# A change to a kernel

A Trainium2 kernel in Tile for eight cores. Each change is traced through the code before it is run; then its result is given, and at the end why.

## The inputs

From the reference program:

~~~python
kernel_name = 'mk_adaln_ffn_d1_seqx_r2_a36507'
~~~

The reference program's inputs, by name, type and shape, before any split over the cores:

~~~text
x: bfloat16 [4, 1024, 1024]
fside_BxSxS_0: bfloat16 [4, 1024, 1024]
cond_512: bfloat16 [4, 256]
L0_cond_w: bfloat16 [1024]
L0_cond_u: bfloat16 [1024]
L0_ffn_weight: bfloat16 [1024, 1024]
L0_ffn_bias: bfloat16 [1024]
~~~

## The kernel

This version passes the check below.

~~~python
from concourse import mybir, bass
from concourse.libnrt import PhysicalAddress, logical_to_physical_core_id, get_dma_mask_from_physical
from concourse.masks import make_identity
AF = mybir.ActivationFunctionType
OP = mybir.AluOpType
AX = mybir.AxisListType
ET = mybir.EngineType
BF = mybir.dt.bfloat16
F32 = mybir.dt.float32
CORES = ("core_a", "core_b", "hbm")
NB = 4
ORDER = """
Ta0 c1 cpe kca0 cw cs Tb0 c2 eka0 ce va0 kcb0 vb0 c3 ekb0 T1
wsg id0a0 v1 sl0 id0b0 sd0a0 wred kc1 X0 ekva0 c4 euk0 id10 ekvb0 wd X1
wpe0 sd0b0 c5 ek1 in00 wpe1 cu sd10 c7 xb02 ekm1 c6 wcp1 cde0 sn00 wcp0
eukve0 wbc in10 lne0 sn10 cdo0 rqe0 eukvo0 id01 lno0 euk1 id11 ekv1 rqo0 sd01 cne0
tabS cno0 sd11 xb10 in01 sig0 nmo0 in11 X2 xb00 nme0 sig1 a2a0 X3 sig2 sn01
xb01 T2 sig3 g10 eukvo1 g00 cde1 v2 cdo1 kc2 xb13 f0a0 tabE sn11 eukve1 aek2
f0b0 xb11 ek2 f1a0 o00 id02 lne1 snd00 sd02 f1b0 lno1 rqe1 o10 cne1 ekv2 rqo1
nme1 cno1 nmo1 sl2 T3 snd10 a2a1 id12 euk2 in02 eukve2 in12 sd12 v3 kc3 cde2
aek3 g01 cdo2 sn02 ek3 g11 f0a1 sn12 id03 lne2 id13 eukvo2 f0b1 lno2 rqe2 cne2
sd03 ekv3 rqo2 o01 cno2 nme2 sl3 snd01 f1a1 nmo2 f1b1 a2a2 euk3 sd13 in03 eukve3
o11 in13 snd11 cde3 sn03 cdo3 lne3 g02 sn13 lno3 g12 f0a2 rqo3 rqe3 cne3 eukvo3
nme3 f0b2 xb12 cno3 o02 snd02 nmo3 f1a2 a2a3 f1b2 xb03 o12 g03 snd12 g13 f0a3
f0b3 o0x3 o0y3 f1a3 snd0x3 snd0y3 f1b3 o1x3 o1y3 snd1x3 snd1y3
""".split()
GATE = 'VGGV'
WCOPY = 'S'
EKV_POOL = '123'
EUK = 'dass'
INJ_DVE = '23'
C4 = 'G'
WRED = 'S'
WSG = 'V'
E30 = 10686474581524.463
def input_shard_spec():
    return {
        "x": (None, CORES, None),
        "fside_BxSxS_0": (None, None, CORES),
        "L0_cond_w": (CORES,),
        "L0_cond_u": (CORES,),
        "L0_ffn_weight": (CORES, None),
    }
def kernel(tc, ins, outs):
    nc = tc.nc
    V, S, G, T, SP = nc.vector, nc.scalar, nc.gpsimd, nc.tensor, nc.sync
    x, kv, cond = ins["x"], ins["fside_BxSxS_0"], ins["cond_512"]
    w, u = ins["L0_cond_w"], ins["L0_cond_u"]
    wt, bias = ins["L0_ffn_weight"], ins["L0_ffn_bias"]
    out = outs[0]
    groups = [list(range(8))]
    with (
        tc.sbuf_pool(name="const", bufs=1) as cp,
        tc.sbuf_pool(name="work", bufs=2) as wp,
        tc.psum_pool(name="ptr", bufs=2) as ptr,
        tc.psum_pool(name="pu", bufs=2) as pu,
        tc.psum_pool(name="pf", bufs=2) as pf,
        tc.psum_pool(name="po", bufs=2) as po,
    ):
        wall = cp.tile([128, 8, 1024], BF, name="wall")
        arecv = [cp.tile([128, 8, 128], BF, name=f"arecv{b}") for b in range(NB)]
        pieces = [
            [(i * n, n) for i in range(1024 // n)] for n in (512, 512, 512, 256)
        ]
        orecv = [
            [cp.tile([128, 7, n], BF, name=f"orecv{b}_{lo}") for lo, n in pieces[b]] for b in range(NB)
        ]
        kload0 = [cp.tile([128, 4, 128], BF, name=f"kload0{h}") for h in range(2)]
        kload = [None] + [cp.tile([128, 8, 128], BF, name=f"kload{b}") for b in range(1, NB)]
        xrow = [cp.tile([128, 1024], BF, name=f"xrow{b}") for b in range(NB)]
        wsb = cp.tile([128, 1024], BF, name="wsb")
        condr = cp.tile([NB, 256], BF, name="condr")
        wu = cp.tile([128, 2], BF, name="wu")
        biasb = cp.tile([128, 1024], BF, name="biasb")
        def load_k0(h):
            SP.dma_start(out=kload0[h][:], in_=kv[0, h * 512 : (h + 1) * 512].rearrange("(p j) c -> p j c", j=4))
        def load_k(b):
            SP.dma_start(out=kload[b][:], in_=kv[b].rearrange("(p j) c -> p j c", j=8))
        with tc.manual_schedule(engines={ET.SP}):
            load_k0(0)
            SP.dma_start(out=condr[:], in_=cond[:, :])
            load_k0(1)
            SP.dma_start(out=wu[:, 0:1], in_=w[:].rearrange("(c o) -> c o", o=1))
            SP.dma_start(out=wu[:, 1:2], in_=u[:].rearrange("(c o) -> c o", o=1))
            load_k(1)
            SP.dma_start(out=wsb[:], in_=wt[:, :])
            for b in range(NB):
                SP.dma_start(out=xrow[b][:], in_=x[b])
            SP.dma_start(out=biasb[:], in_=bias[:].rearrange("(o f) -> o f", o=1).broadcast_to([128, 1024]))
            load_k(2)
            load_k(3)
        pid = SP.partition_id()
        ident = cp.tile([128, 128], BF, name="ident")
        make_identity(nc, ident[:])
        def small(name, n=NB, p=128):
            return cp.tile([p, n], F32, name=name)
        ones, sums, sdiag = small("ones", 128, NB), small("sums", 1, NB), small("sdiag", NB, NB)
        tf, dec, dec2, fac, lnfac, cap, lnf, lna = (small(n) for n in ("tf", "dec", "dec2", "fac", "lnfac", "cap", "lnf", "lna"))
        half1, slackb, uf, eu, kcap, ew, e1, tiny, thirty, lnhalf, asum, al2 = (
            small(n, 1) for n in ("half1", "slackb", "uf", "eu", "kcap", "ew", "e1", "tiny", "thirty", "lnhalf", "asum", "al2")
        )
        diag = [cp.tile([128, 128], BF, name=f"diag{b}") for b in range(NB)]
        sgn = cp.tile([128, 1024], BF, name="sgn")
        wdiag = cp.tile([128, 128], BF, name="wdiag")
        wmine = cp.tile([128, 1024], BF, name="wmine")
        sig = [cp.tile([128, 8, 128], BF, name=f"sig{b}") for b in range(NB)]
        dummy = cp.tile([128, 512], BF, name="dummy")
        xb = [[cp.tile([128, 512], F32, name=f"xb{b}{h}") for h in range(2)] for b in range(NB)]
        aek = {}
        for b in map(int, INJ_DVE):
            aek[b] = [cp.tile([128, 513], BF, name=f"aek{b}{e}") for e in range(2)]
            G.memset(aek[b][0][:, 512:513], 0.0)
            G.memset(aek[b][1][:, 0:1], 0.0)
        st = [dict() for _ in range(NB)]
        g = {}
        ops = {}
        with (
            tc.collective(
                replica_groups=groups,
                shared_outs=[wall[:]] + [t[:] for t in arecv] + [t[:] for ts in orecv for t in ts],
                sems=1 + NB + sum(len(p) for p in pieces),
            ) as cc,
            tc.manual_schedule(engines={ET.Activation, ET.PE, ET.DVE, ET.Pool, ET.SP}),
        ):
            sw, sa, so = cc.sems[0], cc.sems[1 : 1 + NB], cc.sems[1 + NB :]
            def warm(n):
                ps = po.tile([128, 512], F32, name="pout")
                for _ in range(n):
                    T.matmul(ps[:], dummy[:, 0:128], dummy[:], start=True, stop=True)
            def c1():
                V.tensor_reduce(sums[:], condr[:], AX.X, OP.add)
                V.tensor_scalar(sdiag[:], ident[0:NB, 0:NB], sums[:, 0:1], None, OP.mult)
            def cpe():
                g["pc"] = pu.tile([128, NB], F32, name="pc", tag="u")
                T.matmul(g["pc"][:], ones[:], sdiag[:], start=True, stop=True)
            def cw():
                S.activation(ew[:], wu[:, 0:1], AF.Exp)
                S.activation(e1[:], ew[:], AF.Exp, scale=-1.0, bias=lnhalf[:, 0:1])
            def c2():
                V.tensor_scalar(tf[:], g["pc"][:], -1.0, 80.0, OP.mult, OP.min)
            def ce():
                S.activation(tf[:], tf[:], AF.Exp)
            def c3():
                V.tensor_scalar(tf[:], tf[:], 1.0, None, OP.add)
                V.reciprocal(tf[:], tf[:])
                V.tensor_scalar(dec[:], tf[:], 1.0, e1[:, 0:1], OP.add, OP.mult)
                V.tensor_scalar(diag[0][:], ident[:], dec[:, 0:1], None, OP.mult)
                V.tensor_tensor(dec2[:], dec[:], dec[:], OP.mult)
            def cs():
                V.tensor_copy(uf[:], wu[:, 1:2])
                V.tensor_scalar(slackb[:], uf[:], -1.0, 30.0, OP.mult, OP.add)
                V.tensor_scalar(kcap[:], slackb[:], 30.0, 88.0, OP.max, OP.min)
            def cu():
                S.activation(eu[:], uf[:], AF.Exp)
            def c4():
                eng = G if C4 == "G" else V
                eng.tensor_scalar(fac[:], tf[:], 0.2, 0.8, OP.mult, OP.add)
                eng.tensor_scalar(cap[:], fac[:], 1e8, None, OP.mult)
                for b in range(1, NB):
                    eng.tensor_scalar(diag[b][:], ident[:], dec[:, b : b + 1], None, OP.mult)
            def c7():
                S.activation(lnf[:], tf[:], AF.Ln, scale=0.5, bias=half1[:, 0:1])
            def c6():
                V.tensor_scalar(lna[:], lnf[:], ew[:, 0:1], None, OP.subtract)
            def c5():
                S.activation(lnfac[:], fac[:], AF.Ln)
            def wred():
                if WRED == "S":
                    S.activation(wmine[:], wsb[:], AF.Abs, accum_out=asum[:, 0:1])
                else:
                    V.tensor_reduce(asum[:], wsb[:], AX.X, OP.add, apply_absolute_value=True)
            def wsg():
                (G if WSG == "G" else V).tensor_scalar(sgn[:], wsb[:], 0.0, 0.5, OP.is_ge, OP.subtract)
            def wd():
                V.tensor_scalar(al2[:], asum[:], 2.0 / 1024.0, None, OP.mult)
                V.tensor_scalar(wdiag[:], ident[:], al2[:, 0:1], None, OP.mult)
            def wpe(h):
                g[h] = po.tile([128, 512], F32, name="pout")
                for i in range(4):
                    cb = h * 4 + i
                    T.matmul(g[h][:, i * 128 : (i + 1) * 128], sgn[:, cb * 128 : (cb + 1) * 128], wdiag[:], start=True, stop=True)
            def wcp(h):
                cols = slice(h * 512, (h + 1) * 512)
                if WCOPY == "S":
                    S.activation(wmine[:, cols], g[h][:], AF.Copy)
                else:
                    V.tensor_copy(wmine[:, cols], g[h][:])
            def wbc():
                inc = cc.remote_dma_broadcast_einops(wall[:], wmine[:], remote_sem=sw, repeat="R p f -> S p R f")
                cc.wait_inc(sw, inc, acquire=[wall[:]])
            def sig_t(b):
                pt = ptr.tile([128, 8, 128], BF, name="pt")
                for j in range(8):
                    T.transpose(pt[:, j, :], xrow[b][:, j * 128 : (j + 1) * 128], ident[:])
                st[b]["sigt"] = pt
            def sigmoid(b):
                S.activation(sig[b][:], st[b]["sigt"][:], AF.Sigmoid)
            def interleave(t):
                return t.rearrange("c e (p j) -> c e j p", j=2)
            def t0(h):
                pt = st[0][f"pt{h}"] = ptr.tile([128, 2, 2, 128], BF, name="pt")
                for j in range(4):
                    T.transpose(pt[:, j % 2, j // 2, :], kload0[h][:, j, :], ident[:])
            def kc0(h):
                kc = st[0][f"kc{h}"] = cp.tile([128, 2, 256], BF, name=f"kc0{h}")
                V.tensor_scalar(interleave(kc[:]), st[0][f"pt{h}"][:], 30.0, None, OP.min)
            def v0(h):
                if h == 0:
                    st[0]["v"] = wp.tile([128, 2, 512], BF, name="v", bufs=3)
                S.activation(interleave(st[0]["v"][:, :, 256 * h : 256 * h + 256]), st[0][f"pt{h}"][:], AF.Copy)
            def ek0(h):
                ek = st[0][f"ek{h}"] = cp.tile([128, 2, 256], BF, name=f"ek0{h}")
                S.activation(ek[:], st[0][f"kc{h}"][:], AF.Exp)
            def ekv0(h):
                if h == 0:
                    st[0]["ekv"] = wp.tile([128, 2, 512], BF, name="ekv")
                cols = slice(256 * h, 256 * h + 256)
                V.tensor_tensor(st[0]["ekv"][:, :, cols], st[0][f"ek{h}"][:], st[0]["v"][:, :, cols], OP.mult)
            def id00(h):
                ea, eb = st[0]["ek0"], st[0].get("ek1")
                up = st[0][f"ud0{h}"] = pu.tile([128, 512], F32, name="up", tag="u")
                cur = ea if h == 0 else eb
                T.matmul(up[:, 0:256], ident[:], cur[:, 0, :], start=True, stop=False)
                if h == 1:
                    T.matmul(up[:, 0:1], diag[0][:], ea[:, 1, 255:256], start=False, stop=False)
                T.matmul(up[:, 1:256], diag[0][:], cur[:, 1, 0:255], start=False, stop=True)
            def sd00(h):
                a2 = dec2[:, 0:1].broadcast_to([128, 256])
                if h == 0:
                    st[0]["rd0"] = wp.tile([128, 512], BF, name="rd0")
                res = st[0]["rd0"]
                cols = slice(256 * h, 256 * h + 256)
                V.tensor_tensor_scan(
                    res[:, cols], a2, st[0][f"ud0{h}"][:, 0:256], 0.0 if h == 0 else res[:, 255:256], OP.mult, OP.add
                )
            def id10():
                ea, eb = st[0]["ek0"], st[0]["ek1"]
                up = st[0]["ud1"] = pu.tile([128, 512], F32, name="up", tag="u")
                T.matmul(up[:, 0:256], ident[:], ea[:, 1, :], start=True, stop=False)
                T.matmul(up[:, 256:512], ident[:], eb[:, 1, :], start=False, stop=False)
                T.matmul(up[:, 0:255], diag[0][:], ea[:, 0, 1:256], start=False, stop=False)
                T.matmul(up[:, 255:511], diag[0][:], eb[:, 0, :], start=False, stop=True)
            def front_t(b):
                pt = ptr.tile([128, 2, 4, 128], BF, name="pt")
                for j in range(8):
                    T.transpose(pt[:, j % 2, j // 2, :], kload[b][:, j, :], ident[:])
                st[b]["pt"] = pt
            def front_v(b):
                v = wp.tile([128, 2, 512], BF, name="v", bufs=3)
                S.activation(v[:].rearrange("c e (p j) -> c e j p", j=4), st[b]["pt"][:], AF.Copy)
                st[b]["v"] = v
            def front_kc(b):
                st[b]["kc"] = wp.tile([128, 2, 512], BF, name="kc")
                V.tensor_scalar(st[b]["kc"][:], st[b]["v"][:], kcap[:, 0:1] if EUK[b] == "a" else 30.0, None, OP.min)
            def front_ek(b):
                st[b]["ek"] = st[b]["E"] = wp.tile([128, 2, 512], BF, name="E")
                S.activation(st[b]["ek"][:], st[b]["kc"][:], AF.Exp)
            def front_ekm(b):
                st[b]["ek"] = wp.tile([128, 2, 512], BF, name="ekm", bufs=1)
                V.tensor_scalar(st[b]["ek"][:], st[b]["E"][:], E30, None, OP.min)
            def front_aek(b):
                S.activation(aek[b][0][:, 0:512], st[b]["kc"][:, 0, :], AF.Exp, bias=lna[:, b : b + 1])
                S.activation(aek[b][1][:, 1:513], st[b]["kc"][:, 1, :], AF.Exp, bias=lna[:, b : b + 1])
            def front_ekv(b):
                st[b]["ekv"] = wp.tile([128, 2, 512], BF, name="ekv")
                eng = G if str(b) in EKV_POOL else V
                eng.tensor_tensor(st[b]["ekv"][:], st[b]["ek"][:], st[b]["v"][:], OP.mult)
            def front_sl(b):
                st[b]["sl"] = wp.tile([128, 2, 512], F32, name="slack", bufs=1)
                if EUK[b] == "d":
                    V.tensor_scalar(st[b]["sl"][:], st[b]["v"][:], uf[:, 0:1], 30.0, OP.add, OP.min)
                else:
                    S.activation(st[b]["sl"][:], st[b]["v"][:], AF.Relu, scale=-1.0, bias=slackb[:, 0:1])
            def front_euk(b):
                st[b]["euk"] = wp.tile([128, 2, 512], BF, name="euk")
                if EUK[b] == "a":
                    V.tensor_scalar(st[b]["euk"][:], st[b]["E"][:], eu[:, 0:1], E30, OP.mult, OP.min)
                elif EUK[b] == "d":
                    S.activation(st[b]["euk"][:], st[b]["sl"][:], AF.Exp)
                else:
                    S.activation(st[b]["euk"][:], st[b]["sl"][:], AF.Exp, scale=-1.0, bias=thirty[:, 0:1])
            def front_eukv(b, e):
                st[b][f"eukv{e}"] = wp.tile([128, 512], BF, name=f"eukv{e}")
                G.tensor_tensor(st[b][f"eukv{e}"][:], st[b]["euk"][:, e, :], st[b]["v"][:, e, :], OP.mult)
            SRC = {"d": "ek", "n": "ekv"}
            def inject(b, nm, back):
                if b == 0 and nm == "d":
                    return id10()
                d, src = diag[b][:], st[b][SRC[nm]]
                if nm == "d" and b in aek:
                    up = st[b][f"u{nm}{back}"] = wp.tile([128, 512], BF, name=f"ub{back}")
                    if back:
                        V.tensor_tensor(up[:], src[:, 1, :], aek[b][0][:, 1:513], OP.add)
                    else:
                        V.tensor_tensor(up[:], src[:, 0, :], aek[b][1][:, 0:512], OP.add)
                    return
                up = pu.tile([128, 512], F32, name="up", tag="u")
                if not back:
                    T.matmul(up[:], ident[:], src[:, 0, :], start=True, stop=False)
                    T.matmul(up[:, 1:512], d, src[:, 1, 0:511], start=False, stop=True)
                else:
                    T.matmul(up[:], ident[:], src[:, 1, :], start=True, stop=False)
                    T.matmul(up[:, 0:511], d, src[:, 0, 1:512], start=False, stop=True)
                st[b][f"u{nm}{back}"] = up
            def scan(b, nm, back):
                a2 = dec2[:, b : b + 1].broadcast_to([128, 512])
                up = st[b][f"u{nm}{back}"]
                res = wp.tile([128, 512], BF, name=f"r{nm}{back}")
                if not back:
                    V.tensor_tensor_scan(res[:], a2, up[:], 0.0, OP.mult, OP.add)
                else:
                    V.tensor_tensor_scan(res[:, ::-1], a2, up[:, ::-1], 0.0, OP.mult, OP.add)
                st[b][f"r{nm}{back}"] = res
            def combine(b, nm, e):
                d = diag[b][:]
                ctr = st[b]["euk"][:, e, :] if nm == "d" else st[b][f"eukv{e}"][:]
                fe, bo = st[b][f"r{nm}0"], st[b][f"r{nm}1"]
                ps = pf.tile([128, 512], F32, name="ps", tag="f")
                T.matmul(ps[:], ident[:], ctr, start=True, stop=False)
                T.matmul(ps[:], d if e else ident[:], fe[:], start=False, stop=False)
                T.matmul(ps[:], ident[:] if e else d, bo[:], start=False, stop=True)
                st[b][f"c{nm}{e}"] = ps
            def ln(b, e):
                st[b][f"ln{e}"] = wp.tile([128, 512], F32, name=f"ln{e}", bufs=1)
                S.activation(st[b][f"ln{e}"][:], st[b][f"cd{e}"][:], AF.Ln, bias=tiny[:, 0:1])
            def rq(b, e):
                st[b][f"rq{e}"] = wp.tile([128, 512], BF, name=f"rq{e}")
                S.activation(st[b][f"rq{e}"][:], st[b][f"ln{e}"][:], AF.Exp, scale=-1.0, bias=lnfac[:, b : b + 1])
            def num(b, e):
                if "at" not in st[b]:
                    st[b]["at"] = wp.tile([128, 8, 128], BF, name="at")
                atv = st[b]["at"][:].rearrange("c s q -> c (s q)").rearrange("c (m e) -> c e m", e=2)
                V.scalar_tensor_tensor(atv[:, e, :], st[b][f"rq{e}"][:], cap[:, b : b + 1], st[b][f"cn{e}"][:], OP.min, OP.mult)
            def a2a(b):
                inc = cc.remote_dma_broadcast_einops(arecv[b][:], st[b]["at"][:], remote_sem=sa[b], rearrange="R p S q -> S p R q")
                cc.wait_inc(sa[b], inc, acquire=[arecv[b][:]])
            def xbias(b, h):
                cols = slice(h * 512, (h + 1) * 512)
                G.tensor_tensor(xb[b][h][:], xrow[b][:, cols], biasb[:, cols], OP.add)
            def gate(b, h):
                st[b][f"am{h}"] = wp.tile([128, 4, 128], BF, name=f"am{h}")
                blk = slice(4 * h, 4 * h + 4)
                eng = V if GATE[b] == "V" else G
                eng.tensor_tensor(st[b][f"am{h}"][:], arecv[b][:, blk, :], sig[b][:, blk, :], OP.mult)
            def ffn(b, h, part):
                if part == 0:
                    st[b][f"po{h}"] = po.tile([128, 512], F32, name="pout")
                for r in range(4 * part, 4 * part + 4):
                    T.matmul(
                        st[b][f"po{h}"][:],
                        st[b][f"am{part}"][:, r % 4, :],
                        wall[:, 4 * h : 4 * h + 4, r * 128 : (r + 1) * 128],
                        start=r == 0,
                        stop=r == 7,
                    )
            def ffn_out(b, i):
                lo, n = pieces[b][i]
                h, c = lo // 512, lo % 512
                ob = st[b][f"ob{i}"] = wp.tile([128, n], BF, name=f"ob{i}_{n}", bufs=n // 256)
                V.tensor_tensor(ob[:], st[b][f"po{h}"][:, c : c + n], xb[b][h][:, c : c + n], OP.add)
            def send(b, i):
                lo, n = pieces[b][i]
                sem, ob, dst_t = so[sum(len(p) for p in pieces[:b]) + i], st[b][f"ob{i}"], orecv[b][i]
                for arm in tc.SwitchCoreId([ET.Pool], n=128):
                    rank = arm.logical % 8
                    base = arm.logical - rank
                    node = arm.node_id_4
                    if rank == 0:
                        inc = 0
                        for k in range(1, 8):
                            src = logical_to_physical_core_id(base + k, node)
                            inc += bin(get_dma_mask_from_physical(src, arm.pa.phys)).count("1")
                        cc.wait_entry_barrier(synchronizes=[])
                        cc.wait_inc(sem, inc, acquire=[dst_t[:]])
                    else:
                        dst = PhysicalAddress.from_phys(logical_to_physical_core_id(base, node), node_id=node)
                        cc.remote_dma(
                            dst_t[:, rank - 1, :],
                            ob[:],
                            remote_sem=sem,
                            pid=dst.pnc,
                            routing_id=dst.rid,
                            dma_engine_mask=get_dma_mask_from_physical(arm.pa.phys, dst.phys),
                        )
                ov = out[b].rearrange("(r q) o -> q r o", q=128)[:, :, lo : lo + n]
                with tc.If(pid == 0):
                    SP.dma_start(out=ov[:, 0, :], in_=ob[:])
                    SP.dma_start(out=ov[:, 1:8, :], in_=dst_t[:])
            for f in (c1, cpe, cw, c2, ce, c3, cs, cu, c4, c5, c6, c7, wred, wsg, wd, wbc):
                ops[f.__name__] = f
            ops["tabS"] = lambda: S.preload_act_table_set("sigmoid_and_others")
            ops["tabE"] = lambda: S.preload_act_table_set("natural_log_exp_and_others")
            def add(name, f, *args):
                ops[name] = lambda: f(*args)
            for h in range(2):
                add(f"wpe{h}", wpe, h)
                add(f"wcp{h}", wcp, h)
                for nm, f in (("T", t0), ("kc", kc0), ("v", v0), ("ek", ek0), ("ekv", ekv0), ("id0", id00), ("sd0", sd00)):
                    add(f"{nm}{'ab'[h]}0", f, h)
            for b in range(NB):
                for nm, f in (
                    ("T", front_t), ("v", front_v), ("kc", front_kc), ("ek", front_ek), ("ekv", front_ekv),
                    ("ekm", front_ekm), ("aek", front_aek), ("sl", front_sl), ("euk", front_euk), ("X", sig_t), ("sig", sigmoid), ("a2a", a2a),
                ):
                    add(f"{nm}{b}", f, b)
                for h in range(2):
                    e = "eo"[h]
                    for nm in "dn":
                        add(f"i{nm}{h}{b}", inject, b, nm, h)
                        add(f"s{nm}{h}{b}", scan, b, nm, h)
                        add(f"c{nm}{e}{b}", combine, b, nm, h)
                    for nm, f in (("eukv", front_eukv), ("ln", ln), ("rq", rq), ("nm", num)):
                        add(f"{nm}{e}{b}", f, b, h)
                    for nm, f in (("g", gate), ("xb", xbias)):
                        add(f"{nm}{h}{b}", f, b, h)
                    names = (f"{h}",) if b < 3 else (f"{h}x", f"{h}y")
                    for q, nm in enumerate(names):
                        add(f"o{nm}{b}", ffn_out, b, len(names) * h + q)
                        add(f"snd{nm}{b}", send, b, len(names) * h + q)
                    add(f"f{h}a{b}", ffn, b, h, 0)
                    add(f"f{h}b{b}", ffn, b, h, 1)
            S.preload_act_table_set("natural_log_exp_and_others")
            V.memset(dummy[:], 0.0)
            V.memset(lnhalf[:], -0.6931471805599453)
            V.memset(tiny[:], 1e-19)
            V.memset(half1[:], 0.5)
            V.memset(thirty[:], 30.0)
            V.memset(ones[:], 1.0)
            warm(7)
            for name in ORDER:
                ops[name]()
~~~

## The check

Each version is built for the chip and then run in the instruction-level simulator with its race detector on. The run must end, and the outputs must be finite and agree with the reference within bounds. A version can fail by a data race, a semaphore race, a deadlock, NaN or inf, wrong values, a read of memory that it has not written, or a refusal by the build. The simulator fills memory that was never written with NaN and refuses most reads of bytes that still belong to an earlier tile. Tile gives a tile its slot at its first write; tiles of one tag take their slots in the order in which the code first writes them, while other ready work may be reordered; a deadlock over slots is found when the kernel is built.

## Change 1, to the kernel above

~~~diff
--- before.py
+++ after.py
@@ -104,7 +104,7 @@
         wdiag = cp.tile([128, 128], BF, name="wdiag")
         wmine = cp.tile([128, 1024], BF, name="wmine")
         sig = [cp.tile([128, 8, 128], BF, name=f"sig{b}") for b in range(NB)]
-        dummy = cp.tile([128, 512], BF, name="dummy")
+        dummy = cp.tile([128, 256], BF, name="dummy")
         xb = [[cp.tile([128, 512], F32, name=f"xb{b}{h}") for h in range(2)] for b in range(NB)]
         aek = {}
         for b in map(int, INJ_DVE):
@@ -118,15 +118,16 @@
             tc.collective(
                 replica_groups=groups,
                 shared_outs=[wall[:]] + [t[:] for t in arecv] + [t[:] for ts in orecv for t in ts],
-                sems=1 + NB + sum(len(p) for p in pieces),
+                sems=1 + NB + sum(len(p) for p in pieces) + 3,
             ) as cc,
             tc.manual_schedule(engines={ET.Activation, ET.PE, ET.DVE, ET.Pool, ET.SP}),
         ):
-            sw, sa, so = cc.sems[0], cc.sems[1 : 1 + NB], cc.sems[1 + NB :]
+            sw, sa, so, loc = cc.sems[0], cc.sems[1 : 1 + NB], cc.sems[1 + NB : -3], cc.sems[-3:]
+            sent = []
             def warm(n):
                 ps = po.tile([128, 512], F32, name="pout")
                 for _ in range(n):
-                    T.matmul(ps[:], dummy[:, 0:128], dummy[:], start=True, stop=True)
+                    T.matmul(ps[:, 0:256], dummy[:, 0:128], dummy[:], start=True, stop=True)
             def c1():
                 V.tensor_reduce(sums[:], condr[:], AX.X, OP.add)
                 V.tensor_scalar(sdiag[:], ident[0:NB, 0:NB], sums[:, 0:1], None, OP.mult)
@@ -356,10 +357,11 @@
             def ffn_out(b, i):
                 lo, n = pieces[b][i]
                 h, c = lo // 512, lo % 512
-                ob = st[b][f"ob{i}"] = wp.tile([128, n], BF, name=f"ob{i}_{n}", bufs=n // 256)
+                ob = st[b][f"ob{i}"] = cp.tile([128, n], BF, name=f"ob{b}_{i}")
                 V.tensor_tensor(ob[:], st[b][f"po{h}"][:, c : c + n], xb[b][h][:, c : c + n], OP.add)
             def send(b, i):
                 lo, n = pieces[b][i]
+                k = len(sent)
                 sem, ob, dst_t = so[sum(len(p) for p in pieces[:b]) + i], st[b][f"ob{i}"], orecv[b][i]
                 for arm in tc.SwitchCoreId([ET.Pool], n=128):
                     rank = arm.logical % 8
@@ -367,25 +369,42 @@
                     node = arm.node_id_4
                     if rank == 0:
                         inc = 0
-                        for k in range(1, 8):
-                            src = logical_to_physical_core_id(base + k, node)
+                        for r in range(1, 8):
+                            src = logical_to_physical_core_id(base + r, node)
                             inc += bin(get_dma_mask_from_physical(src, arm.pa.phys)).count("1")
                         cc.wait_entry_barrier(synchronizes=[])
                         cc.wait_inc(sem, inc, acquire=[dst_t[:]])
                     else:
                         dst = PhysicalAddress.from_phys(logical_to_physical_core_id(base, node), node_id=node)
+                        mask = get_dma_mask_from_physical(arm.pa.phys, dst.phys)
+                        if k >= 3:
+                            settle(k - 3, mask)
                         cc.remote_dma(
                             dst_t[:, rank - 1, :],
                             ob[:],
                             remote_sem=sem,
                             pid=dst.pnc,
                             routing_id=dst.rid,
-                            dma_engine_mask=get_dma_mask_from_physical(arm.pa.phys, dst.phys),
+                            dma_engine_mask=mask,
+                            local_sem=loc[k % 3],
                         )
+                sent.append(ob)
                 ov = out[b].rearrange("(r q) o -> q r o", q=128)[:, :, lo : lo + n]
                 with tc.If(pid == 0):
                     SP.dma_start(out=ov[:, 0, :], in_=ob[:])
                     SP.dma_start(out=ov[:, 1:8, :], in_=dst_t[:])
+            def settle(k, mask):
+                cc.wait_inc(loc[k % 3], bin(mask).count("1"), block_collective=True)
+            def settle_all():
+                for arm in tc.SwitchCoreId([ET.Pool], n=128):
+                    rank = arm.logical % 8
+                    if rank:
+                        dst = PhysicalAddress.from_phys(
+                            logical_to_physical_core_id(arm.logical - rank, arm.node_id_4), node_id=arm.node_id_4
+                        )
+                        mask = get_dma_mask_from_physical(arm.pa.phys, dst.phys)
+                        for k in range(len(sent) - 3, len(sent)):
+                            settle(k, mask)
             for f in (c1, cpe, cw, c2, ce, c3, cs, cu, c4, c5, c6, c7, wred, wsg, wd, wbc):
                 ops[f.__name__] = f
             ops["tabS"] = lambda: S.preload_act_table_set("sigmoid_and_others")
@@ -426,6 +445,7 @@
             V.memset(half1[:], 0.5)
             V.memset(thirty[:], 30.0)
             V.memset(ones[:], 1.0)
-            warm(7)
+            warm(14)
             for name in ORDER:
                 ops[name]()
+            settle_all()
~~~

### Trace

1. The hunks in order.
 - `dummy` goes from [128, 512] to [128, 256] BF, in the const pool.
 - `sems=` grows by 3.
 - `so` becomes `cc.sems[1 + NB : -3]`, `loc` is `cc.sems[-3:]`, and `sent = []` is new.
 - `warm` writes `ps[:, 0:256]` of a `pout` tile from the smaller `dummy`.
 - `ob` moves from the work pool (rotating tags) to the const pool under `ob{b}_{i}`.
 - `send` gains `k = len(sent)`, renames the inner loop variable to `r`, calls `settle(k - 3, mask)` when `k >= 3`, passes `local_sem=loc[k % 3]`, and appends to `sent`.
 - `settle` and `settle_all` are new waits on Pool.
 - `warm(7)` becomes `warm(14)`, and `settle_all()` ends the program.

2. `dummy` and `warm`. `T.matmul(ps[:, 0:256], dummy[:, 0:128], dummy[:], start=True, stop=True)` has K=128, M=128, N=256. The output is 256 fp32, or 1 KiB, inside one 2 KiB bank. `V.memset(dummy[:], 0.0)` writes all 256 columns before `warm(14)`. Does any reader see the `pout` tile? None does; the next `pout` tiles are `wpe0` and `wpe1`, whose matmuls each have `start=True` and together write columns 0 to 511. In the Trainium skill's page on PSUM, `first_mm` clears the bits of the whole bank and overwrites its own output, so columns 256 to 511 left untouched by the warm matmuls do no harm. All these writers are TensorE, whose matmuls complete in program order.

3. Semaphore slices. `pieces` has 2+2+2+4 = 10 entries, so the count is 1+4+10+3 = 18. `so` covers indices 5 to 14, ten entries; `loc` covers 15 to 17. The index in `send` runs from 0 (b=0, i=0) to 6+3 = 9 (b=3, i=3). Every index falls inside, and no `so` entry overlaps `loc`.

4. SBUF growth. New `ob` tiles: six of 1024 bytes and four of 512, giving 8192. Removed: two tags of 512 columns with 2 buffers (4096) and four tags of 256 columns with 1 buffer (2048), giving 6144. `dummy` gives back 512. Net growth is 1536 bytes, so the total must be formed, padding each tile to 32 bytes.

5. Const pool before the change:
 - `wall` 16384, `arecv` 8192, `orecv` 4×14336 = 57344: 81920.
 - `kload0` 2048, `kload` 6144, `xrow` 8192, `wsb` 2048, `condr` 512, `wu` 32, `biasb` 2048: 102944.
 - `ident` 256; small tiles 512 + 32 + 32 + 8×32 + 12×32 = 1216: 104416.
 - `diag` 1024, `sgn` 2048, `wdiag` 256, `wmine` 2048, `sig` 8192, `dummy` 1024: 119008.
 - `xb` 16384, `aek` 4×1056 = 4224, `kc0*` 2048, `ek0*` 2048: 143712.

6. Work pool without `ob`: `v` 6144, `ekv` 4096, four result tags 8192, `kc` 4096, `E` 4096, `ekm` 2048, `slack` 4096, `euk` 4096, `eukv` 4096, `ub` 4096, `ln` 4096, `rq` 4096, `at` 4096, `am` 4096. The sum is 61440. Old total: 143712 + 61440 + 6144 = 211296. New total: 143200 + 8192 + 61440 = 212832. The Trainium skill's page on SBUF gives 224 KiB active less 16 KiB of DMA scratch: 212992. So by the page's figure at most 160 bytes remain. With the old `dummy` the total would be 213344, over the limit, so the shrink is what makes it fit. Whether `make_identity` or the collective takes further space is not printed.

7. `ob` lifetime. Each pair (b, i) is called once: `o00`, `o10`, `o01`, `o11`, `o02`, `o12`, `o0x3`, `o0y3`, `o1x3`, `o1y3`. Each name is distinct, and each tile is written whole by `V.tensor_tensor(ob[:], ...)` before its `snd` entry in ORDER. No slot is reused, so a DMA still reading `ob` meets no later writer. That matters because completion is now reported on `loc`. The write-before-send dependency is still carried by the operand `ob[:]` of `cc.remote_dma`.

8. Name check. `settle` is defined after `send` but before ORDER runs, so the closure resolves. The former loop variable `k` would have overwritten the new `k` in the rank 0 arm; the rename `for r in range(1, 8)` keeps `k` intact across arms. `sent.append(ob)` stands outside the arms, so `sent` grows once per send, not 128 times.

9. The ring by hand, for an arm of rank 3 and mask of m bits. Sends 0, 1, 2 use `loc[0]`, `loc[1]`, `loc[2]` with no wait. Send 3 runs `settle(0, mask)`, which waits m on `loc[0]`, and only then issues on `loc[0]`. Send 6 settles send 3 on `loc[0]`; send 9 settles send 6 on `loc[0]`. In `settle_all`, `len(sent)` is 10, so k = 7, 8, 9 waits on `loc[1]`, `loc[2]`, `loc[0]`. Ten sends, ten settles, none left over.

10. Can two sends in flight meet one wait? The skill's DMA page warns of this when two DMAs share a semaphore. Here send k on `loc[k % 3]` follows the wait for send k-3 on the same Pool queue, so each semaphore has at most one DMA in flight. Closed by `if k >= 3: settle(k - 3, mask)`.

11. Does the amount agree? Rank 0 sums `bin(get_dma_mask_from_physical(src, arm.pa.phys)).count("1")` per sender for the remote semaphore, one increment per engine. `settle` expects the same popcount of the very mask given to `remote_dma`. Whether the local side counts likewise, and how `wait_inc` keeps its count over repeated waits and over arms, is not printed.

12. Could the Pool waits close a cycle? A non-zero rank waits only for its own DMA into rank 0's `orecv`, a const buffer written once per piece. That completion needs no instruction of rank 0 beyond what the sends needed before. The code of rank 0's arm has no `loc` send and no call of `settle`. Pool's later gates (`g11`, `g02`, `g12`) are delayed but depend on nothing behind them in the queue. Send 3 (`snd11`) waits for send 0, issued long before.

13. Rank 0's output path is untouched: `wait_inc(sem, inc, acquire=[dst_t[:]])` and then SP reads `ob` and `dst_t`. The const `ob` has no later writer to conflict with that read.

14. Weighing. The riskiest new access is the repeated use of three local semaphores, closed by `settle(k - 3, mask)` and the final loop in `settle_all`. Remaining doubts are the SBUF slack, at most 160 bytes, and the unseen counting inside `wait_inc`; the first would be a refusal by the build, the second a hang or a semaphore race. No printed line leads to either. The forecast is a pass.

Verdict before the run: it passes the check (chance of passing: 74 in 100).

### Result

The version passed the check.

## Why change 1 passed

A near version failed with a semaphore race:

~~~text
concourse.bass_interp.WorkerRaceCondition: Worker process crashed during simulation: 5 (exit code 1), 6 (exit code 1), 7 (exit code 1), 8 (exit code 1)
Worker 5 raised bass_rust.SemaphoreRace: DVE (I-8416) waits for semaphore $117 collective_16_88 >= 16, which can be met by Pool (I-697) (incremented it to 8), Pool (I-1411) (incremented it to 16) and also by Pool (I-697) (incremented it to 8), Pool (I-4333) (incremented it to 24): on hardware the wait may pass after either.
(The other workers' errors are in this exception's `raised`, and on stderr.)
~~~

From that version to this one:

~~~diff
--- before.py
+++ after.py
@@ -105,5 +105,5 @@
         wmine = cp.tile([128, 1024], BF, name="wmine")
         sig = [cp.tile([128, 8, 128], BF, name=f"sig{b}") for b in range(NB)]
-        dummy = cp.tile([128, 512], BF, name="dummy")
+        dummy = cp.tile([128, 256], BF, name="dummy")
         xb = [[cp.tile([128, 512], F32, name=f"xb{b}{h}") for h in range(2)] for b in range(NB)]
         aek = {}
@@ -128,5 +128,5 @@
                 ps = po.tile([128, 512], F32, name="pout")
                 for _ in range(n):
-                    T.matmul(ps[:], dummy[:, 0:128], dummy[:], start=True, stop=True)
+                    T.matmul(ps[:, 0:256], dummy[:, 0:128], dummy[:], start=True, stop=True)
             def c1():
                 V.tensor_reduce(sums[:], condr[:], AX.X, OP.add)
@@ -358,5 +358,5 @@
                 lo, n = pieces[b][i]
                 h, c = lo // 512, lo % 512
-                ob = st[b][f"ob{i}"] = wp.tile([128, n], BF, name=f"ob{i}_{n}", bufs=n // 256)
+                ob = st[b][f"ob{i}"] = cp.tile([128, n], BF, name=f"ob{b}_{i}")
                 V.tensor_tensor(ob[:], st[b][f"po{h}"][:, c : c + n], xb[b][h][:, c : c + n], OP.add)
             def send(b, i):
@@ -395,5 +395,5 @@
                     SP.dma_start(out=ov[:, 1:8, :], in_=dst_t[:])
             def settle(k, mask):
-                cc.wait_inc(loc[k % 3], bin(mask).count("1"), acquire_for_writing=[sent[k][:]], block_collective=True)
+                cc.wait_inc(loc[k % 3], bin(mask).count("1"), block_collective=True)
             def settle_all():
                 for arm in tc.SwitchCoreId([ET.Pool], n=128):
@@ -446,5 +446,5 @@
             V.memset(thirty[:], 30.0)
             V.memset(ones[:], 1.0)
-            warm(7)
+            warm(14)
             for name in ORDER:
                 ops[name]()
~~~

The change most easily breaks at the three recycled semaphores, `loc[k % 3]`. They hold because, between the sends, only Pool waits on them. `settle` passes no buffer, so no other engine's access waits for the count, and with `block_collective=True` its wait runs on Pool and holds the later sends. Under `if k >= 3`, send k-3 is therefore settled before send k adds to the same semaphore. The last three waits come from `settle_all`.

The near version's settle also passed `acquire_for_writing=[sent[k][:]]`, and its `ob` came from rotating `wp` tags. A later `ffn_out` writing that slot on DVE then had to wait for the count. The message shows such a wait: DVE (I-8416) waits for `collective_16_88 >= 16`, which can be met by increments reaching 8 and then 16, or 8 and then 24. It does not say which send or arm made I-1411 and I-4333. Arms may announce different totals on one slot: the settle inside an arm waits for that arm's count, but the `ffn_out` after the join waits for the largest over the arms, and the join pads the other arms up to it. On a core whose send gave only 8, a wait for 16 needs 8 more, and both the pad and the next send on the slot can supply them; which of I-1411 and I-4333 is which is not printed. Pool's wait orders the next send but not DVE's wait.

This version removes the waiter twice. `ob` is a `cp` tile named per (b, i), written once, and the argument is gone. The rule, from the message and from how `wait_inc` counts over arms: a count that a second engine waits on must not be reachable by a different increment that is ordered neither after that wait nor after the increments it counts.

On a chip. No chip run of this version is shown, and a pass in the simulator leaves that open.

The trace in hindsight. The forecast was right. Step 7 (no slot reused) and step 10 (Pool settles before it reissues) decided it. Step 12 is false in "Pool's later gates (`g11`, `g02`, `g12`)": in ORDER, `g11` comes before `snd01` and `snd11`, so no settle precedes it; only `g02` and `g12` follow `snd11`. These recounts agree: 18 semaphores, ten sends, 212832 bytes. Step 11 left the counting inside `wait_inc` open, and step 6 left any space taken by `make_identity` or the collective open. The pass settles both for the build and the simulator only. The trace did not ask whether an engine other than Pool waits on `loc`, or what differing arm totals do to such a wait.

To carry over. When a change recycles a completion semaphore over several sends, list every engine that waits on it, including waits that `acquire_for_writing=` gives to a buffer's next writer. Check for each of those waits, not only Pool's, that the next increment of that slot is ordered after the wait or after the increments that the wait counts.
